# A change to a kernel

A Trainium2 kernel in raw Bass. Each change is traced through the code before it is run; then its result is given, and at the end why.

## The inputs

The reference program's inputs, by name, type and shape:

~~~text
x: float32 [8, 100, 512]
ctx_1024: float32 [8, 722, 512]
L0_xattn_Wq: float32 [512, 512]
L0_xattn_bq: float32 [512]
L0_xattn_Wk: float32 [512, 512]
L0_xattn_bk: float32 [512]
L0_xattn_Wv: float32 [512, 512]
L0_xattn_bv: float32 [512]
L0_xattn_Wo: float32 [512, 512]
L0_xattn_bo: float32 [512]
L0_ffn_theta: float32 [512, 512]
L0_ffn_phi: float32 [512, 512]
L0_ffn_theta_noise: float32 [512, 512]
L0_ffn_phi_noise: float32 [512, 512]
~~~

## The kernel

This version passes the check below. Parts that the changes do not touch are left out, as marked.

~~~python
from contextlib import ExitStack
import concourse.bass as bass
from concourse import mybir
F32 = mybir.dt.float32
BF16 = mybir.dt.bfloat16
F16 = mybir.dt.float16
I32 = mybir.dt.int32
ALU = mybir.AluOpType
ACT = mybir.ActivationFunctionType
AX = mybir.AxisListType.X
AXY = mybir.AxisListType.XY
P = 128
# ... lines 13 to 22 stand in the diff
SUM_TOL = 1e-5
# ... lines 24 to 30 stand in the diff
    for _ in range(lead):
        next(w, None)
    for _ in a:
        for _ in range(every):
            next(w, None)
    for _ in w:
        pass
def build_kernel(nc, x, ctx_in, Wq, bq, Wk, bk, Wv, bv, Wo, bo, theta, phi, theta_noise, phi_noise, out):
    B, L, D = x.shape
    N = 722
    H = 16
    DH = D // H
    DC = D // P
    G = H // DC
    HH = H // 2
    NH = 2 * B
    NP = CK * KC
    HALF = N // 2
    SCALE = float(DH) ** -0.5
    NCAND = 8 * PIECES
    cuts = [N * i // PIECES for i in range(PIECES + 1)]
    assert D == DC * P and tuple(ctx_in.shape[2:]) == (KC, DC, CK)
    PHASES = range(-1, NH + 2)
    def units_of(i):
        return [(i, 0, HH)] if i < NH - 1 else [(i, 0, G), (i + 1, G, HH)]
# ... lines 56 to 98 left out
    with es:
        def sb(name, shape, dt=F32):
            return es.enter_context(nc.sbuf_tensor(name, shape, dt))
        def sem(name):
            return es.enter_context(nc.semaphore(name))
        wq, wo = sb("wq", [P, DC, D]), sb("wo", [P, DC, D])
        wk2, wv2 = sb("wk2", [P, 2, DC, D], F16), sb("wv2", [P, 2, DC, D], F16)
        wcos, wsin = sb("wcos", [P, DC, D]), sb("wsin", [P, DC, D])
        ctx_f = sb("ctx_f", [P, 3, DC, CK])
        ctx2 = sb("ctx2", [P, 2, DC, NP], F16)
        k_f = sb("k_f", [P, 2, HALF])
        ks = sb("ks", [P, 2, 2, N], F16)
        kst = sb("kst", [P, 3, HH, NP], F16)
        qn = sb("qn", [L, H, 3 * DH], F16)
        qst = sb("qst", [P, 2, H, L], F16)
        tt = sb("tt", [L, HH, 3], F16)
        t_rest = sb("t_rest", [L, 2, HH])
        v = sb("v", [P, 3, KC, D // 2])
        S = sb("S", [P, H, N])
        pT = sb("pT", [P, 3, 2, G * L])
        aT = sb("aT", [P, DC, L])
        xT = x2T = sb("xT", [P, DC, L])
        ident = sb("ident", [P, P])
        ident16 = sb("ident16", [P, L], F16)
        ones = sb("ones", [L, 1])
        bk_c, bv_c = sb("bk_c", [P, DC]), sb("bv_c", [P, DC])
# ... lines 125 to 129 left out
        q_f, x2n = sq[:, 0, :], sq[:, 1, :]
        cand = sb("cand", [L, HH, NCAND])
        dif, over = sb("dif", [L, HH, NCAND]), sb("over", [L, HH, NCAND], BF16)
        fold = sb("fold", [L, HH, 2 + NCAND // 2], BF16)
        tau = sb("tau", [L, 2, HH])
        f_sum, step_t, n_over, n_now = (sb(n, [L, HH]) for n in ("f_sum", "step_t", "n_over", "n_now"))
        zero, minus = sb("zero", [L, 1]), sb("minus", [L, 1])
        order_c, code, ranked = (sb(n, [1, HH]) for n in ("order_c", "code", "ranked"))
        ranked_i = sb("ranked_i", [1, HH], I32)
        again, againT = sb("again", [P, 32]), sb("againT", [P, 32])
        again_m = sb("again_m", [1, P // 32])
# ... lines 141 to 146 stand in the diff
        mask_row = over[:, :, :].rearrange("p g n -> p (g n)")[:, 0:N]
        s_flat = S[:, :, :].rearrange("p h n -> p (h n)")
        wk_f = s_flat[:, 0:DC * D].rearrange("p (c n) -> p c n", c=DC)
        wv_f = s_flat[:, HH * N:HH * N + DC * D].rearrange("p (c n) -> p c n", c=DC)
        v_flat = v[:, :, :, :].rearrange("p a k n -> p (a k n)")
        noise_c = v_flat[:, 0:DC * D].rearrange("p (c n) -> p c n", c=DC)
        ctx_first = s_flat[:, DC * D:DC * D + 3 * DC * CK].rearrange("p (k c n) -> p k c n", k=3, c=DC)
        noise_s = s_flat[:, HH * N + DC * D:HH * N + 2 * DC * D].rearrange("p (c n) -> p c n", c=DC)
        bq_r = att[0:1, :]
        turns = pT[:, :, :, :].rearrange("p a c n -> p (a c n)")[:, 0:DC * D].rearrange("p (c n) -> p c n", c=DC)
        ring2 = es.enter_context(nc.psum_tensor("ring2", [P, 2, 2, 512], F32))
        ring1 = es.enter_context(nc.psum_tensor("ring1", [P, 3, 512], F32))
        mix_bank = es.enter_context(nc.psum_tensor("mix_bank", [P, 512], F32))
        mix_ps, flag_ps = mix_bank[:, 0:L], mix_bank[0:1, P:P + HH]
        in_xq, in_xr, in_bias, in_bo = (sem(n) for n in ("in_xq", "in_xr", "in_bias", "in_bo"))
        in_ctx = [sem(f"in_ctx{n}") for n in range(3)]
        in_first = [sem(f"in_first{n}") for n in range(3)]
        kst_in = [sem(f"kst_in{n}") for n in range(2)]
# ... lines 165 to 173 stand in the diff
        mix_done, aT_ready = sem("mix_done"), sem("aT_ready")
        tau_ready, flag_ready, flag_sum, verified, tau_step, tau_split = (
            sem(n) for n in ("tau_ready", "flag_ready", "flag_sum", "verified", "tau_step", "tau_split"))
        step, fix, check_step = sem("step"), sem("fix"), sem("check_step")
        ln1_stat, ln1_sd, xn_ready = sem("ln1_stat"), sem("ln1_sd"), sem("xn_ready")
        ln2_stat, ln2_sd, x2n_ready = sem("ln2_stat"), sem("ln2_sd"), sem("x2n_ready")
        res_ready, x1_ready, sqsum_ready, root_ready, y_ready = (
            sem(n) for n in ("res_ready", "x1_ready", "sqsum_ready", "root_ready", "y_ready"))
        def seen1(key):
            return one[key] + 1
# ... lines 184 to 189 left out
        def _(sp):
            def weight(dst, src, done):
                sp.dma_start(dst, src.rearrange("(c p) n -> p c n", p=P)).then_inc(done, 16)
            def load_ctx(b, kc):
                n = KC * b + kc
                if 3 <= n < KC:
                    sp.dma_start(ctx_first[:, n - 3, :, :], ctx_in[b, :, kc, :, :]).then_inc(in_first[n - 3], 16)
                    return
                if n >= KC:
                    sp.wait_ge(ctx_lo_ready, n - 2 if n >= KC + 3 else n - 5)
                sp.dma_start(ctx_f[:, n % 3, :, :], ctx_in[b, :, kc, :, :]).then_inc(in_ctx[n % 3], 16)
            def load_xq(b):
                if b > 0:
                    sp.wait_ge(one_read, seen1(("xT", b - 1)))
                sp.dma_start(xq[:, :], x[b, :, :]).then_inc(in_xq, 16)
            def load_xr(b):
                if b > 0:
                    sp.wait_ge(x1_ready, b)
                sp.dma_start(xr[:, :], x[b, :, :]).then_inc(in_xr, 16)
            def stack_k(b, m):
                half = 2 * b + m // 2
                n = DC * b + m
                if half >= 3:
                    sp.wait_ge(two_full, two["st", half - 3, 1, KC // 2 - 1] + 1)
                sp.wait_ge(one_read, seen1(("k", b, m, 1)))
                for j in range(G):
                    rows, head = slice(DH * j, DH * (j + 1)), G * (m % 2) + j
                    for at in (0, 2 * DH):
                        sp.dma_start(kst[at:at + DH, half % 3, head, 0:N], ks[rows, n % 2, 0, :]).then_inc(kst_in[n % 2], 16)
                sp.wait_ge(k_lo_ready, k_use[b, m, 1] + 1)
                for j in range(G):
                    rows, head = slice(DH * j, DH * (j + 1)), G * (m % 2) + j
                    sp.dma_start(kst[DH:2 * DH, half % 3, head, 0:N], ks[rows, n % 2, 1, :]).then_inc(kst_in[n % 2], 16)
            def store(b):
                sp.wait_ge(y_ready, b + 1)
                sp.dma_start(out[b, :, :], att[:, :]).then_inc(stored, 16)
# ... lines 226 to 228 left out
            sp.dma_start(bq_r, bq.rearrange("(a n) -> a n", a=1)).then_inc(in_bias, 16)
            for dst, src in ((bk_c, bk), (bv_c, bv)):
                sp.dma_start(dst[:, :], src.rearrange("(m p) -> p m", p=P),
                             allow_slow_non_contiguous=True).then_inc(in_bias, 16)
            weight(wcos[:, :, :], theta, in_angle[0])
            weight(noise_c, theta_noise, in_angle[0])
            weight(wsin[:, :, :], phi, in_angle[1])
            weight(noise_s, phi_noise, in_angle[1])
            weight(wv_f, Wv, in_wv)
            stack_k(0, 0)
# ... lines 239 to 244 stand in the diff
                load_ctx(1, kc)
            for i in range(NH + 2):
# ... lines 247 to 270 left out
            sp.wait_ge(stored, 16 * B)
        @block.gpsimd
        def _(pool):
            pool.memset(ident[:, :], 0.0).then_inc(pool_const, 1)
            pool.wait_ge(pool_const, 1)
            pool.affine_select(out=ident[:, :], in_=ident[:, :], compare_op=ALU.not_equal, fill=1.0,
                               base=0, pattern=[[-1, P]], channel_multiplier=1).then_inc(pool_const, 1)
            pool.wait_ge(pool_const, 2)
            pool.tensor_scalar(ident16[:, :], ident[:, 0:L], 1.0, None, ALU.mult).then_inc(pool_const, 1)
            pool.wait_ge(pool_const, 3)
            pool.memset(ones[:, :], 1.0).then_inc(pool_const, 1)
            pool.wait_ge(pool_const, 4)
            pool.memset(one16[:, :], 1.0 / W_SCALE).then_inc(pool_const, 1)
# ... lines 284 to 292 stand in the diff
                pool.wait_ge(ctx_hi_ready, n + 1)
                pool.tensor_tensor(ctx2[:, 1, :, at], ctx_f[:, n % 3, :, :], ctx2[:, 0, :, at],
                                   ALU.subtract).then_inc(ctx_lo_ready, 1)
                pool.wait_ge(ctx_lo_ready, n + 1)
            def low_k(b, m, half):
                n, u = DC * b + m, k_use[b, m, half]
                at = slice(HALF * half, HALF * (half + 1))
                pool.wait_ge(one_read, seen1(("k", b, m, half)))
                pool.tensor_tensor(ks[:, n % 2, 1, at], k_f[:, u % 2, :], ks[:, n % 2, 0, at],
                                   ALU.subtract).then_inc(k_lo_ready, 1)
                pool.wait_ge(k_lo_ready, u + 1)
            def low_q(b):
                pool.wait_ge(one_read, seen1(("q", b)))
                pool.tensor_tensor(qn[:, :, 2 * DH:3 * DH], q_f.rearrange("p (h d) -> p h d", h=H),
                                   qn[:, :, 0:DH], ALU.subtract).then_inc(q_lo_ready, 1)
                pool.wait_ge(q_lo_ready, b + 1)
            def residual(b):
# ... lines 310 to 312 left out
                pool.tensor_tensor(xr[:, :], xr[:, :], bo_b[:, :], ALU.add).then_inc(res_ready, 1)
                pool.wait_ge(res_ready, b + 1)
            def attended_x(b):
                pool.wait_ge(one_read, seen1(("o", b)))
                if b > 0:
                    pool.wait_ge(y_ready, b)
                pool.tensor_tensor(x1[:, :], att[:, :], xr[:, :], ALU.add).then_inc(x1_ready, 1)
                pool.wait_ge(x1_ready, b + 1)
            def sum_squares(b):
                pool.wait_ge(one_read, seen1(("ffn", b, 1)))
                pool.tensor_tensor(sq[:, 1, :], sq[:, 0, :], sq[:, 1, :], ALU.add).then_inc(sqsum_ready, 1)
                pool.wait_ge(sqsum_ready, b + 1)
            def y_of(b):
                pool.wait_ge(root_ready, b + 1)
                pool.tensor_tensor(att[:, :], x1[:, :], sq[:, 0, :], ALU.add).then_inc(y_ready, 1)
                pool.wait_ge(y_ready, b + 1)
            def split_tau(i, u, lo, hi):
# ... lines 330 to 334 left out
                pool.tensor_scalar(value, tau[:, i % 2, lo:hi], -1.0 / T_SCALE, None, ALU.mult).then_inc(tau_step, 1)
                pool.wait_ge(tau_step, n + 1)
                pool.tensor_scalar(parts[:, :, 0], value, 1.0, None, ALU.mult).then_inc(tau_step, 1)
                pool.wait_ge(tau_step, n + 2)
                pool.tensor_tensor(rest, value, parts[:, :, 0], ALU.subtract).then_inc(tau_step, 1)
                pool.wait_ge(tau_step, n + 3)
                pool.tensor_scalar(parts[:, :, 1], rest, 1.0, None, ALU.mult).then_inc(tau_step, 1)
                pool.wait_ge(tau_step, n + 4)
                pool.tensor_tensor(parts[:, :, 2], rest, parts[:, :, 1], ALU.subtract).then_inc(tau_step, 1)
                pool.wait_ge(tau_step, n + 5)
                pool.sem_inc(tau_split, 1)
            pool.wait_ge(in_bias, 48)
            pool.tensor_scalar(bq_r, bq_r, W_SCALE, None, ALU.mult).then_inc(bq_ready, 1)
            pool.wait_ge(bq_ready, 1)
            pool.tensor_scalar(bq2[:, 0, :], bq_r, 1.0, None, ALU.mult).then_inc(bq_ready, 1)
            pool.wait_ge(bq_ready, 2)
            pool.tensor_tensor(bq2[:, 1, :], bq_r, bq2[:, 0, :], ALU.subtract).then_inc(bq_ready, 1)
            pool.wait_ge(bq_ready, 3)
            for i in PHASES:
                b, odd = divmod(i, 2)
                attended = 0 <= i - 1 < NH
                if odd:
# ... lines 357 to 360 left out
                        for unit in units_of(i - 1):
                            split_tau(i - 1, *unit)
# ... lines 363 to 371 stand in the diff
                    if b < B:
                        low_k(b, 2, 0)
# ... lines 374 to 377 left out
                    if 0 <= b - 2 < B:
                        y_of(b - 2)
# ... lines 380 to 387 stand in the diff
                    if b > 0:
                        residual(b - 1)
# ... lines 390 to 392 left out
        def _(pe):
            def slot1(key):
                n = one[key]
                if n >= 3:
                    pe.wait_ge(one_read, n - 2)
# ... lines 398 to 403 left out
            def three_terms(psum, lhs, w, done):
                for c in range(DC):
                    for n, (i, j) in enumerate(((0, 0), (0, 1), (1, 0))):
# ... lines 407 to 410 left out
                    yield
            def k_of(b, m, half):
                if m == 0 and b == 0 and half == 0:
                    pe.wait_ge(split_ready, 1)
                pe.wait_ge(ctx_lo_ready, KC * b + KC // 2 * (half + 1))
                psum = slot1(("k", b, m, half))[:, 0:HALF]
                yield from three_terms(psum, lambda c, i: wk2[:, i, c, m * P:(m + 1) * P],
                                       lambda c, j: ctx2[:, j, c, half * HALF:(half + 1) * HALF], one_full)
            def v_of(b, kc):
                if b == 0 and kc == 0:
                    pe.wait_ge(split_ready, 2)
                psum = slot1(("v", b, kc))[0:CK, :]
                yield from three_terms(psum, lambda c, i: ctx2[:, i, c, kc * CK:(kc + 1) * CK],
# ... lines 424 to 433 left out
            def q_of(b):
                if b == 0:
                    pe.wait_ge(in_wq, 16)
                    pe.wait_ge(bq_ready, 3)
                pe.wait_ge(one_read, seen1(("xT", b)))
# ... lines 439 to 455 left out
            def ffn_of(b):
# ... lines 457 to 459 left out
                if b == 0:
                    pe.wait_ge(ffn_w, 2)
                pe.wait_ge(one_read, seen1(("x2T", b)))
# ... lines 463 to 469 left out
            def sum_flags(i, u, lo, hi):
                pe.wait_ge(flag_ready, u + 1)
                if i > 0:
                    pe.wait_ge(aT_ready, 2 * i + lo // G)
# ... lines 474 to 476 left out
            def scores(i, heads):
                b, part = divmod(i, 2)
                for h in heads:
                    if h % G == 0:
                        n = DC * b + 2 * part + h // G
                        pe.wait_ge(kst_in[n % 2], 16 * 3 * G * (n // 2 + 1))
# ... lines 483 to 485 left out
                    for half in range(2):
                        last = nc.tensor.matmul(psum[0:L, half, 0:HALF], qst[0:3 * DH, b % 2, HH * part + h, :],
                                                kst[0:3 * DH, i % 3, h, half * HALF:(half + 1) * HALF],
                                                start=True, stop=True)
                    last.then_inc(two_full, 1)
                    yield
            def transpose_q(b):
                pe.wait_ge(q_lo_ready, b + 1)
                for part in range(2):
                    psum = slot2(("qT", b, part))
                    for h in range(HH):
                        last = nc.tensor.matmul(psum[0:3 * DH, h // G, (h % G) * L:(h % G + 1) * L],
                                                qn[:, HH * part + h, :], ident16[0:L, :], start=True, stop=True)
                    last.then_inc(two_full, 1)
                    yield
            def mix(i, g, c2):
                if c2 == 0:
                    pe.wait_ge(aT_ready, 2 * i + g)
                if g == 0 and i % 2 == 0:
                    pe.wait_ge(one_read, seen1(("v", i // 2, 2 * c2 + 1)))
                pe.wait_ge(two_read, seen2(("st", i, g, c2)))
                for c in range(2):
                    kc = 2 * c2 + c
                    for j in range(G):
                        last = nc.tensor.matmul(mix_ps[DH * j:DH * (j + 1), :],
                                                v[0:CK, i % 3, kc, DH * (G * g + j):DH * (G * g + j + 1)],
                                                pT[0:CK, st_unit(i, g, c2) % 3, c, j * L:(j + 1) * L],
                                                start=(kc == 0), stop=(kc == KC - 1))
                last.then_inc(mix_done, 1)
            def attend(i, u, lo, hi):
                b, part = divmod(i, 2)
                pe.wait_ge(tau_split, u + 1)
                pe.wait_ge(verified, u + 1)
                if i < 3:
                    pe.wait_ge(four_ready, i + 1)
                psum = slot2(("tau", u))
                for h in range(lo, hi):
                    last = nc.tensor.matmul(psum[96:99, h // G, (h % G) * L:(h % G + 1) * L], tt[:, h, :],
                                            ident16[0:L, :], start=True, stop=True)
                last.then_inc(two_full, 1)
                yield
                pe.wait_ge(two_read, seen2(("tau", u)))
                before = None
                for g in range(lo // G, hi // G):
                    for c2 in range(KC // 2):
                        psum = slot2(("st", i, g, c2))
                        for c in range(2):
                            kc = 2 * c2 + c
                            for j in range(G):
                                last = nc.tensor.matmul(psum[0:CK, c, j * L:(j + 1) * L],
                                                        kst[0:99, i % 3, G * g + j, kc * CK:(kc + 1) * CK],
                                                        qst[0:99, b % 2, HH * part + G * g + j, :],
                                                        start=True, stop=True)
                        last.then_inc(two_full, 1)
                        yield
                        if before:
                            mix(*before)
                            yield
                        before = (i, g, c2)
                mix(*before)
                yield
            def chain(*parts):
                for part in parts:
                    yield from part
            def run(steps, n):
                for _ in range(n):
                    next(steps, None)
            pe.wait_ge(pool_const, 6)
            for i in PHASES:
# ... lines 555 to 557 left out
                heads = scores(i + 1, range(HH)) if scored else iter(())
# ... lines 559 to 600 left out
        def _(act):
# ... lines 602 to 609 left out
            def k_of(b, m, half):
# ... lines 611 to 613 left out
                if n >= 2 and half == 0:
                    act.wait_ge(kst_in[n % 2], 16 * 3 * G * (n // 2))
                nc.scalar.activation(ks[:, n % 2, 0, at], src, ACT.Identity, bias=bk_c[:, m:m + 1],
                                     scale=1.0 / W_SCALE)
                if u >= 2:
                    act.wait_ge(k_lo_ready, u - 1)
                nc.scalar.activation(k_f[:, u % 2, :], src, ACT.Identity, bias=bk_c[:, m:m + 1],
                                     scale=1.0 / W_SCALE).then_inc(one_read, 1)
            def v_of(b, kc):
# ... lines 623 to 625 left out
                if kc == 0 and b == 0:
                    act.wait_ge(angle_step, 1)
                for part in range(2):
                    evicted = copy(v[0:CK, (2 * b + part) % 3, kc, :], src[0:CK, D // 2 * part:D // 2 * (part + 1)],
                                   scale=1.0 / W_SCALE)
# ... lines 631 to 636 stand in the diff
                    act.wait_ge(in_first[n - 3], 16)
                    src = ctx_first[:, n - 3, :, :]
                else:
# ... lines 640 to 642 left out
            def xT_of(b):
                copy(xT[:, :, :], full1(("xT", b))[:, 0:DC * L].rearrange("p (m l) -> p m l", m=DC))\
                    .then_inc(one_read, 1)
            def q_of(b):
# ... lines 647 to 651 left out
                heads = src.rearrange("p (h d) -> p h d", h=H)
                copy(qn[:, :, 0:DH], heads, scale=SCALE)
                copy(qn[:, :, DH:2 * DH], heads, scale=SCALE)
                copy(q_f, src, scale=SCALE).then_inc(one_read, 1)
            def qT_of(b):
                for part in range(2):
                    src = full2(("qT", b, part))[0:3 * DH, :, 0:G * L]
                    if b >= 2 and part == 0:
                        act.wait_ge(two_full, two["st", 2 * (b - 2) + 1, 1, KC // 2 - 1] + 1)
                    dst = qst[0:3 * DH, b % 2, HH * part:HH * (part + 1), :]
                    copy(dst.rearrange("p (a j) l -> p a (j l)", a=2), src).then_inc(two_read, 1)
            def o_of(b):
# ... lines 664 to 666 left out
                copy(att[:, :], src).then_inc(one_read, 1)
            def ln_sd(b, mv, sd, stat, done):
                act.wait_ge(stat, b + 1)
                nc.scalar.activation(sd[:, 0:1], mv[:, 1:2], ACT.Sqrt, bias=eps_t[:, :]).then_inc(done, 1)
            def x2T_of(b):
                copy(x2T[:, :, :], full1(("x2T", b))[:, 0:DC * L].rearrange("p (m l) -> p m l", m=DC))\
                    .then_inc(one_read, 1)
            def square(b, n):
                src = full1(("ffn", b, n))[0:L, :]
                if n == 0:
                    act.wait_ge(q_lo_ready, min(b + 3, B))
                if b > 0:
                    act.wait_ge(y_ready, b)
                nc.scalar.activation(sq[:, n, :], src, ACT.Square).then_inc(one_read, 1)
            def root(b):
                act.wait_ge(sqsum_ready, b + 1)
                nc.scalar.activation(sq[:, 0, :], sq[:, 1, :], ACT.Sqrt).then_inc(root_ready, 1)
# ... lines 684 to 690 stand in the diff
                     src[0:L, :, 0:HALF]).then_inc(two_read, 1)
            def mixed(i, g):
                act.wait_ge(mix_done, KC // 2 * (2 * i + g + 1))
                m = 2 * (i % 2) + g
                nc.scalar.activation(aT[:, m, :], mix_ps, ACT.Identity, bias=bv_c[:, m:m + 1]).then_inc(aT_ready, 1)
            def attend(i):
                b, part = divmod(i, 2)
                for u, lo, hi in units_of(i):
                    groups = slice(lo // G, hi // G)
                    src = full2(("tau", u))[96:99, groups, 0:G * L]
# ... lines 701 to 707 stand in the diff
                            n = st_unit(i, g, c2)
                            src = full2(("st", i, g, c2))[0:CK, :, 0:G * L]
# ... lines 710 to 712 left out
                            yield
                            if g == 1 and c2 == 0 and lo == 0:
                                mixed(i, 0)
                    mixed(i, hi // G - 1)
                yield
            def run(steps, n):
                for _ in range(n):
# ... lines 720 to 726 stand in the diff
            act.wait_ge(in_bias, 48)
            for i in PHASES:
# ... lines 729 to 731 left out
                if odd:
# ... lines 733 to 741 left out
                        xT_of(b + 1)
                    run(units, 2)
# ... lines 744 to 749 stand in the diff
                    if 0 <= b - 1 < B:
                        x2T_of(b - 1)
# ... lines 752 to 757 left out
                    for h in range(HH):
                        if scored:
# ... lines 760 to 765 stand in the diff
                        k_of(b, 2, 1)
                        k_of(b, 3, 0)
# ... lines 768 to 781 left out
                    run(units, 2)
                    if 0 < b < B:
# ... lines 784 to 792 stand in the diff
                        if h in (3, 7) and b < B:
                            v_of(b, (4 if b > 0 else 1) + h // 4)
# ... lines 795 to 803 left out
        def _(dve):
# ... lines 805 to 807 left out
            def counted(ins):
                ins.then_inc(step, 1)
# ... lines 810 to 815 left out
            def normalise(b, src, mv, sd, dst, sd_done, ready):
                dve.wait_ge(sd_done, b + 1)
                n = counted(nc.vector.reciprocal(sd[:, 1:2], sd[:, 0:1]))
                after(n)
                nc.vector.tensor_scalar(dst, src[:, :], mv[:, 0:1], sd[:, 1:2],
                                        ALU.subtract, ALU.mult).then_inc(ready, 1)
# ... lines 822 to 832 left out
            def thresholds(i, u, lo, hi, found):
                t, heads = tau[:, i % 2, lo:hi], slice(lo, hi)
# ... lines 835 to 841 left out
                for turn, ranks in enumerate(RANKS):
                    E = PIECES * ranks
                    after(n)
                    n = counted(nc.vector.tensor_tensor(
                        dif[:, heads, 0:E].rearrange("p g (n r) -> p g n r", r=ranks), pieces[:, :, :, 0:ranks],
                        t4.broadcast_to([L, W, PIECES, ranks]), ALU.subtract))
                    after(n)
                    n_mask = counted(nc.vector.tensor_scalar(over[:, heads, 0:E], dif[:, heads, 0:E], 0.0, None, ALU.is_ge))
                    n_dif = counted(nc.vector.tensor_scalar(dif[:, heads, 0:E], dif[:, heads, 0:E], 0.0, None, ALU.max))
                    after(n_mask)
                    n_fold = counted(nc.vector.tensor_tensor(fold[:, heads, 2:2 + E // 2], over[:, heads, 0:E // 2],
                                                             over[:, heads, E // 2:E], ALU.add))
                    after(n_dif)
                    counted(nc.vector.reduce_sum(f_sum[:, heads], dif[:, heads, 0:E], AX))
                    after(n_fold)
                    n_count = counted(nc.vector.reduce_sum(n_over[:, heads], fold[:, heads, 0:2 + E // 2], AX))
                    after(n_count)
                    n = counted(nc.vector.reciprocal(step_t[:, heads], n_over[:, heads]))
                    after(n)
                    n = counted(nc.vector.scalar_tensor_tensor(step_t[:, heads], f_sum[:, heads], -1.0, step_t[:, heads],
                                                               ALU.add, ALU.mult))
                    after(n)
                    last = nc.vector.scalar_tensor_tensor(t, step_t[:, heads], STRETCH[turn], t, ALU.mult, ALU.add)
# ... lines 865 to 868 left out
                marks = over[:, heads, :].rearrange("p g (n r) -> p g n r", r=8)
                counted(nc.vector.tensor_tensor(marks[:, :, :, 7:8], pieces[:, :, :, 7:8],
                                                t4.broadcast_to([L, W, PIECES, 1]), ALU.is_lt))
                n = counted(nc.vector.tensor_tensor(marks[:, :, :, 0:7], pieces[:, :, :, 0:7],
                                                    t4.broadcast_to([L, W, PIECES, 7]), ALU.is_ge))
                after(n)
                n = counted(nc.vector.tensor_tensor(fold[:, heads, 2:2 + NCAND // 2], over[:, heads, 0:NCAND // 2],
                                                    over[:, heads, NCAND // 2:NCAND], ALU.add))
                after(n)
                n = counted(nc.vector.reduce_sum(n_now[:, heads], fold[:, heads, :], AX))
# ... lines 879 to 912 stand in the diff
                row = S[0:L, bass.ds(number - 1 + HH * (i % 2), 1), :].rearrange("p a n -> p (a n)")
                dve.sem_clear(fix)
# ... lines 915 to 932 stand in the diff
                dve.wait_ge(fix, 1)
                nc.vector.tensor_scalar(tt[:, lo:hi, 0], t_rest[:, 0, lo:hi], 1.0, None, ALU.mult).then_inc(fix, 1)
                dve.wait_ge(fix, 2)
                nc.vector.tensor_tensor(t_rest[:, 1, lo:hi], t_rest[:, 0, lo:hi], tt[:, lo:hi, 0], ALU.subtract).then_inc(fix, 1)
                dve.wait_ge(fix, 3)
                nc.vector.tensor_scalar(tt[:, lo:hi, 1], t_rest[:, 1, lo:hi], 1.0, None, ALU.mult).then_inc(fix, 1)
                dve.wait_ge(fix, 4)
                nc.vector.tensor_tensor(tt[:, lo:hi, 2], t_rest[:, 1, lo:hi], tt[:, lo:hi, 1], ALU.subtract).then_inc(fix, 1)
                dve.wait_ge(fix, 5)
            def settle(i, u, lo, hi):
                dve.sem_clear(check_step)
                if hi - lo < HH:
                    nc.vector.memset(code[:, :], 0.0).then_inc(check_step, 1)
                    dve.wait_ge(check_step, 1)
                    dve.sem_clear(check_step)
                dve.wait_ge(flag_sum, u + 1)
                nc.vector.scalar_tensor_tensor(code[:, lo:hi], flag_ps[:, lo:hi], 0.5, order_c[:, lo:hi],
                                               ALU.is_gt, ALU.mult).then_inc(check_step, 1)
                dve.wait_ge(check_step, 1)
                nc.vector.max(ranked[:, :], code[:, :]).then_inc(check_step, 1)
                dve.wait_ge(check_step, 2)
# ... lines 954 to 970 stand in the diff
                dve.wait_ge(res_ready, B)
                dve.wait_ge(y_ready, B - 1)
                nc.vector.tensor_tensor(x1[:, :], ring1[0:L, one[key] % 3, :], xr[:, :], ALU.add).then_inc(x1_ready, 1)
                dve.wait_ge(x1_ready, B)
                dve.sem_inc(one_read, 1)
            def last_y():
                dve.wait_ge(one_read, seen1(("ffn", B - 1, 1)))
                nc.vector.tensor_tensor(sq[:, 1, :], sq[:, 0, :], sq[:, 1, :], ALU.add).then_inc(sqsum_ready, 1)
                dve.wait_ge(root_ready, B)
                dve.wait_ge(stored, 16 * (B - 1))
                nc.vector.tensor_tensor(att[:, :], x1[:, :], sq[:, 0, :], ALU.add).then_inc(y_ready, 1)
            def ln2_stats(b):
                dve.wait_ge(x1_ready, b + 1)
                stats(b, x1, st2, mv2, ln2_stat)
            def ln2_apply(b):
# ... lines 986 to 1007 stand in the diff
                dve.wait_ge(ctx_hi_ready, kc + 1)
                nc.vector.tensor_tensor(ctx2[:, 1, :, at], src, ctx2[:, 0, :, at], ALU.subtract).then_inc(ctx_lo_ready, 1)
            def split_weight(n, w2, w_f, loaded):
                dve.wait_ge(loaded, 16)
                nc.vector.tensor_scalar(w2[:, 0, :, :], w_f, W_SCALE, None, ALU.mult).then_inc(weight_step, 1)
                dve.wait_ge(weight_step, n + 1)
# ... lines 1014 to 1019 stand in the diff
            n = [counted(nc.vector.memset(again[:, :], 0.0)), counted(nc.vector.memset(zero[:, :], 0.0)),
                 counted(nc.vector.memset(fold[:, :, 0:2], TINY))][-1]
            after(n)
            ln1_stats(0)
            ln1_apply(0)
# ... lines 1025 to 1034 stand in the diff
                for h in range(HH):
                    found = maxes(i, h)
                    if i == NH - 1:
                        if h == 0:
                            ln2_stats(b - 1)
                        if h == 1:
                            settle(i - 1, *units_of(i - 1)[0])
# ... lines 1042 to 1048 stand in the diff
                        settle(i - 1, *units_of(i - 1)[0])
                    if h == 4 and odd and b >= 1:
                        ln2_stats(b - 1)
                    if h == 6 and odd and b >= 1:
                        ln2_apply(b - 1)
# ... lines 1054 to 1063 stand in the diff
            ln2_apply(B - 1)
            last_y()
_INS = ["x", "ctx_1024", "L0_xattn_Wq", "L0_xattn_bq", "L0_xattn_Wk", "L0_xattn_bk", "L0_xattn_Wv", "L0_xattn_bv",
        "L0_xattn_Wo", "L0_xattn_bo", "L0_ffn_theta", "L0_ffn_phi", "L0_ffn_theta_noise", "L0_ffn_phi_noise"]
def kernel(**inputs):
# ... lines 1069 to 1073 left out
    for name in _INS:
        a = np.asarray(inputs[name])
        if name == "ctx_1024":
            a = np.pad(a, ((0, 0), (0, CK * KC - a.shape[1]), (0, 0)))
            a = a.reshape(a.shape[0], KC, CK, -1, P).transpose(0, 4, 1, 3, 2)
# ... lines 1079 to 1085 left out
~~~

## The check

Each version is built for the chip and then run in the instruction-level simulator with its race detector on. The run must end, and the outputs must be finite and agree with the reference within bounds. A version can fail by a data race, a semaphore race, a deadlock, NaN or inf, wrong values, a read of memory that it has not written, or a refusal by the build. The simulator fills memory that was never written with NaN and refuses most reads of bytes that still belong to an earlier tile.

## Change 1, to the kernel above

~~~diff
--- before.py
+++ after.py
@@ -13,10 +13,8 @@
 CK = 121
 KC = 6
 TWO_PI = 6.283185307179586
-TWO_PI_HI = 6.28125
-TWO_PI_LO = TWO_PI - TWO_PI_HI
 ROUND = 1.5 * 2.0 ** 23
-PI_BELOW = 3.1415925
+TWO_PI_BELOW = 6.283185
 W_SCALE = 64.0
 T_SCALE = 4.0
 LN_EPS = 1e-5
@@ -24,7 +22,7 @@
 PIECES = 16
 RANKS = (2, 4, 6, 7)
 STRETCH = (1.15, 1.1, 1.0, 1.0)
-ROUNDS_MORE = 7
+ROUNDS_MORE = 14
 TINY = 2.0 ** -20
 SCRATCH = 2048
 def weave(a, w, every, lead=0):
@@ -141,6 +139,7 @@
         again_i = sb("again_i", [1, 1], I32)
         count, inv_count, new_sum, delta = (sb(n, [L, 1]) for n in ("count", "inv_count", "new_sum", "delta"))
         eps_t = sb("eps_t", [L, 1])
+        round_up, round_down = sb("round_up", [P, 1]), sb("round_down", [P, 1])
         st1, mv1, sd1 = sb("st1", [L, 6]), sb("mv1", [L, 2]), sb("sd1", [L, 2])
         st2, mv2, sd2 = sb("st2", [L, 6]), sb("mv2", [L, 2]), sb("sd2", [L, 2])
         relu_row = dif[:, :, :].rearrange("p g n -> p (g n)")[:, 0:N]
@@ -165,9 +164,10 @@
         in_wk, in_wq, in_wv, in_wo = (sem(n) for n in ("in_wk", "in_wq", "in_wv", "in_wo"))
         in_angle = [sem("in_theta"), sem("in_phi")]
         stored = sem("stored")
-        pool_const, dve_const, bq_ready, four_ready = (sem(n) for n in ("pool_const", "dve_const", "bq_ready", "four_ready"))
-        split_ready, weight_step, angle_step, angle_ready, ffn_w = (
-            sem(n) for n in ("split_ready", "weight_step", "angle_step", "angle_ready", "ffn_w"))
+        pool_const, dve_const, bq_ready, four_ready, four_in = (
+            sem(n) for n in ("pool_const", "dve_const", "bq_ready", "four_ready", "four_in"))
+        split_ready, weight_step, angle_step, turn_step, ffn_w = (
+            sem(n) for n in ("split_ready", "weight_step", "angle_step", "turn_step", "ffn_w"))
         two_full, two_read, one_full, one_read = (sem(n) for n in ("two_full", "two_read", "one_full", "one_read"))
         ctx_hi_ready, ctx_lo_ready, k_lo_ready, q_lo_ready = (
             sem(n) for n in ("ctx_hi_ready", "ctx_lo_ready", "k_lo_ready", "q_lo_ready"))
@@ -239,6 +239,9 @@
             stack_k(0, 1)
             load_xq(1)
             load_xr(0)
+            sp.wait_ge(four_ready, 1)
+            for n in (1, 2):
+                sp.dma_start(kst[96:99, n, :, :], kst[96:99, 0, :, :]).then_inc(four_in, 16)
             sp.dma_start(bo_b[:, :], bo.rearrange("(a n) -> a n", a=1).broadcast_to([L, D])).then_inc(in_bo, 16)
             weight(wo[:, :, :], Wo, in_wo)
             for kc in range(3):
@@ -284,9 +287,9 @@
             pool.wait_ge(pool_const, 5)
             pool.memset(kst[0:96, :, :, N:NP], 0.0).then_inc(pool_const, 1)
             pool.wait_ge(pool_const, 6)
-            def fours(n):
-                pool.memset(kst[96:99, n, :, :], T_SCALE).then_inc(four_ready, 1)
-                pool.wait_ge(four_ready, n + 1)
+            def fours():
+                pool.memset(kst[96:99, 0, :, :], T_SCALE).then_inc(four_ready, 1)
+                pool.wait_ge(four_ready, 1)
             def low_ctx(b, kc):
                 n = KC * b + kc
                 at = slice(CK * kc, CK * (kc + 1))
@@ -363,9 +366,10 @@
                     if b + 1 < B:
                         low_k(b + 1, 0, 1)
                         low_k(b + 1, 1, 1)
-                        low_q(b + 1)
-                    if i < 2:
-                        fours(i + 1)
+                        if b + 1 > 0:
+                            low_q(b + 1)
+                    if b < 0:
+                        fours()
                     if 0 <= b - 1 < B - 1:
                         sum_squares(b - 1)
                 else:
@@ -380,8 +384,6 @@
                     if b < B:
                         low_k(b, 3, 0)
                         low_k(b, 3, 1)
-                    if i < 2:
-                        fours(i + 1)
                     if b + 1 < B:
                         for kc in range(KC):
                             low_ctx(b + 1, kc)
@@ -631,6 +633,12 @@
                 evicted.then_inc(one_read, 1)
                 if b + 1 < B:
                     high_ctx(b + 1, kc)
+            def whole_turns(i, w):
+                act.wait_ge(angle_step, (1, 3)[i])
+                nc.scalar.activation(turns, w[:, :, :], ACT.Identity, bias=round_up[:, :],
+                                     scale=1.0 / TWO_PI).then_inc(turn_step, 1)
+                act.wait_ge(turn_step, 2 * i + 1)
+                nc.scalar.activation(turns, turns, ACT.Identity, bias=round_down[:, :]).then_inc(turn_step, 1)
             def high_ctx(b, kc):
                 n = KC * b + kc
                 if 3 <= n < KC:
@@ -684,7 +692,7 @@
             def score(i, h):
                 src = full2(("s", i, h))
                 if h == 0 and i == 1:
-                    act.wait_ge(angle_step, 7)
+                    act.wait_ge(angle_step, 2)
                 if h == 0 and i >= 2:
                     act.wait_ge(verified, i - 1)
                 copy(S[0:L, HH * (i % 2) + h, :].rearrange("p (a n) -> p a n", a=2),
@@ -701,7 +709,7 @@
                     dst = qst[96:99, b % 2, HH * part + lo:HH * part + hi, :]
                     copy(dst.rearrange("p (a j) l -> p a (j l)", a=(hi - lo) // G), src).then_inc(two_read, 1)
                     if i == 0:
-                        act.wait_ge(angle_ready, 1)
+                        act.wait_ge(angle_step, 4)
                     yield
                     for g in range(lo // G, hi // G):
                         for c2 in range(KC // 2):
@@ -720,7 +728,7 @@
                     next(steps, None)
             for dst, src, done in ((wk_f, Wk, in_wk), (wq[:, :, :], Wq, in_wq)):
                 act.dma_start(dst, src.rearrange("(c p) n -> p c n", p=P)).then_inc(done, 16)
-            act.wait_ge(dve_const, 1)
+            act.wait_ge(dve_const, 3)
             ln_sd(0, mv1, sd1, ln1_stat, ln1_sd)
             for kc in range(KC):
                 high_ctx(0, kc)
@@ -744,6 +752,8 @@
                     if 0 <= b - 1 < B:
                         ln_sd(b - 1, mv2, sd2, ln2_stat, ln2_sd)
                     run(units, 1)
+                    if b < 0:
+                        whole_turns(0, wcos)
                     if b + 1 < B:
                         q_of(b + 1)
                     run(units, 1)
@@ -760,6 +770,8 @@
                             score(i + 1, h)
                         if h == 3 and 0 <= b - 1 < B:
                             square(b - 1, 1)
+                    if b < 0:
+                        whole_turns(1, wsin)
                 else:
                     if b < B:
                         k_of(b, 2, 0)
@@ -784,9 +796,8 @@
                         v_of(b, 3)
                     run(units, 1)
                     if i == 2:
-                        for n, w in enumerate((wcos, wsin)):
-                            act.wait_ge(angle_ready, n + 1)
-                            nc.scalar.activation(w[:, :, :], w[:, :, :], ACT.Sin).then_inc(ffn_w, 1)
+                        for w in (wcos, wsin):
+                            nc.scalar.activation(w[:, :, :], w[:, :, :], ACT.Sin, scale=TWO_PI_BELOW).then_inc(ffn_w, 1)
                     for h in range(HH):
                         if scored:
                             score(i + 1, h)
@@ -879,34 +890,34 @@
                 after(n)
                 nc.vector.scalar_tensor_tensor(n_now[:, heads], n_now[:, heads], -float(PIECES), n_over[:, heads],
                                                ALU.add, ALU.min).then_inc(flag_ready, 1)
-            def newton(p, t, n, total):
-                nc.vector.tensor_scalar(mask_row, p, 0.0, None, ALU.is_gt, ALU.add,
-                                        accum_out=count[:, :]).then_inc(fix, 1)
-                dve.wait_ge(fix, n + 1)
-                nc.vector.reciprocal(inv_count[:, :], count[:, :]).then_inc(fix, 1)
-                dve.wait_ge(fix, n + 2)
-                nc.vector.scalar_tensor_tensor(delta[:, :], total, -1.0, inv_count[:, :],
-                                               ALU.add, ALU.mult).then_inc(fix, 1)
-                dve.wait_ge(fix, n + 3)
-                nc.vector.tensor_scalar(delta[:, :], delta[:, :], 0.0, None, ALU.max).then_inc(fix, 1)
-                dve.wait_ge(fix, n + 4)
-                nc.vector.tensor_tensor(t, t, delta[:, :], ALU.add).then_inc(fix, 1)
-                nc.vector.scalar_tensor_tensor(p, p, delta[:, :], zero[:, :].broadcast_to([L, N]),
-                                               ALU.subtract, ALU.max, accum_out=new_sum[:, :]).then_inc(fix, 1)
-                dve.wait_ge(fix, n + 6)
-                return n + 6
-            def unfinished(n):
+            def two_steps(t):
+                with dve.Fori(0, 2) as _:
+                    dve.sem_clear(fix)
+                    nc.vector.tensor_scalar(mask_row, relu_row, 0.0, None, ALU.is_gt, ALU.add,
+                                            accum_out=count[:, :]).then_inc(fix, 1)
+                    dve.wait_ge(fix, 1)
+                    nc.vector.reciprocal(inv_count[:, :], count[:, :]).then_inc(fix, 1)
+                    dve.wait_ge(fix, 2)
+                    nc.vector.scalar_tensor_tensor(delta[:, :], new_sum[:, :], -1.0, inv_count[:, :],
+                                                   ALU.add, ALU.mult).then_inc(fix, 1)
+                    dve.wait_ge(fix, 3)
+                    nc.vector.tensor_scalar(delta[:, :], delta[:, :], 0.0, None, ALU.max).then_inc(fix, 1)
+                    dve.wait_ge(fix, 4)
+                    nc.vector.tensor_tensor(t, t, delta[:, :], ALU.add).then_inc(fix, 1)
+                    nc.vector.scalar_tensor_tensor(relu_row, relu_row, delta[:, :], zero[:, :].broadcast_to([L, N]),
+                                                   ALU.subtract, ALU.max, accum_out=new_sum[:, :]).then_inc(fix, 1)
+                    dve.wait_ge(fix, 6)
+            def test_sums():
+                dve.sem_clear(fix)
                 nc.vector.tensor_scalar(again[0:L, 0:1], new_sum[:, :], 1.0 + SUM_TOL, None, ALU.is_gt).then_inc(fix, 1)
-                dve.wait_ge(fix, n + 1)
+                dve.wait_ge(fix, 1)
                 nc.vector.transpose(againT[:, :], again[:, :]).then_inc(fix, 1)
-                dve.wait_ge(fix, n + 2)
+                dve.wait_ge(fix, 2)
                 for q in range(P // 32):
                     nc.vector.reduce_max(again_m[0:1, q:q + 1], againT[32 * q:32 * q + 1, :], AX).then_inc(fix, 1)
-                n += 2 + P // 32
-                dve.wait_ge(fix, n)
+                dve.wait_ge(fix, 2 + P // 32)
                 nc.vector.reduce_max(again_i[:, :], again_m[:, :], AX).then_inc(fix, 1)
-                dve.wait_ge(fix, n + 1)
-                return dve.value_load(again_i[0:1, 0:1], min_val=0, max_val=1)
+                dve.wait_ge(fix, 3 + P // 32)
             def refine(i, number):
                 number = nc.s_assert_within(number, 1, HH, skip_runtime_bounds_check_because="inside If(number > 0)")
                 t = tau[:, i % 2, bass.ds(number - 1, 1)]
@@ -915,18 +926,15 @@
                 nc.vector.scalar_tensor_tensor(relu_row, row, t, zero[:, :].broadcast_to([L, N]),
                                                ALU.subtract, ALU.max, accum_out=new_sum[:, :]).then_inc(fix, 1)
                 dve.wait_ge(fix, 1)
-                n = newton(relu_row, t, 1, new_sum[:, :])
-                n = newton(relu_row, t, n, new_sum[:, :])
-                with dve.If(unfinished(n) > 0):
+                two_steps(t)
+                test_sums()
+                left = dve.value_load(again_i[0:1, 0:1], min_val=0, max_val=1)
+                with dve.If(left > 0):
                     with dve.Fori(0, ROUNDS_MORE) as _:
                         more = dve.value_load(again_i[0:1, 0:1], min_val=0, max_val=1)
                         with dve.If(more > 0):
-                            dve.sem_clear(fix)
-                            n = newton(relu_row, t, 0, new_sum[:, :])
-                            n = newton(relu_row, t, n, new_sum[:, :])
-                            n = newton(relu_row, t, n, new_sum[:, :])
-                            n = newton(relu_row, t, n, new_sum[:, :])
-                            unfinished(n)
+                            two_steps(t)
+                            test_sums()
             def split_again(i, lo, hi):
                 dve.sem_clear(fix)
                 nc.vector.tensor_scalar(t_rest[:, 0, lo:hi], tau[:, i % 2, lo:hi], -1.0 / T_SCALE, None, ALU.mult).then_inc(fix, 1)
@@ -954,17 +962,19 @@
                 nc.vector.tensor_copy(ranked_i[:, :], ranked[:, :]).then_inc(check_step, 1)
                 dve.wait_ge(check_step, 3)
                 first = dve.value_load(ranked_i[0:1, 0:1], min_val=0, max_val=HH)
+                with dve.If(first < 1):
+                    dve.sem_inc(verified, 1)
                 with dve.If(first > 0):
                     dve.wait_ge(tau_split, u + 1)
-                    refine(i, first)
-                    second = dve.value_load(ranked_i[0:1, 1:2], min_val=0, max_val=HH)
-                    with dve.If(second > 0):
-                        with dve.Fori(1, HH) as k:
-                            number = dve.value_load(ranked_i[0:1, bass.ds(k, 1)], min_val=0, max_val=HH)
-                            with dve.If(number > 0):
-                                refine(i, number)
+                    with dve.Fori(0, HH // 2) as pair:
+                        leading = dve.value_load(ranked_i[0:1, bass.ds(2 * pair, 1)], min_val=0, max_val=HH)
+                        with dve.If(leading > 0):
+                            with dve.Fori(0, 2) as k:
+                                number = dve.value_load(ranked_i[0:1, bass.ds(2 * pair + k, 1)], min_val=0, max_val=HH)
+                                with dve.If(number > 0):
+                                    refine(i, number)
                     split_again(i, lo, hi)
-                dve.sem_inc(verified, 1)
+                    dve.sem_inc(verified, 1)
             def last_x1():
                 key = ("o", B - 1)
                 dve.wait_ge(one_full, one[key] + 1)
@@ -986,22 +996,21 @@
                 if b > 0:
                     dve.wait_ge(root_ready, b)
                 normalise(b, x1, mv2, sd2, x2n, ln2_sd, x2n_ready)
-            def angles(i, w, noise, shift):
-                n = [6 * i]
-                def link(ins):
-                    ins.then_inc(angle_step, 1)
-                    n[0] += 1
-                    dve.wait_ge(angle_step, n[0])
+            def link(ins, n):
+                ins.then_inc(angle_step, 1)
+                dve.wait_ge(angle_step, n)
+            def add_noise(i, w, noise, shift):
                 dve.wait_ge(in_angle[i], 32)
-                link(nc.vector.scalar_tensor_tensor(w[:, :, :], w[:, :, :], shift, noise, ALU.add, ALU.add))
-                yield
-                link(nc.vector.tensor_scalar(turns, w[:, :, :], 1.0 / TWO_PI, ROUND, ALU.mult, ALU.add))
-                link(nc.vector.tensor_scalar(turns, turns, ROUND, None, ALU.subtract))
-                link(nc.vector.scalar_tensor_tensor(w[:, :, :], turns, -TWO_PI_HI, w[:, :, :], ALU.mult, ALU.add))
-                link(nc.vector.scalar_tensor_tensor(w[:, :, :], turns, -TWO_PI_LO, w[:, :, :], ALU.mult, ALU.add))
-                link(nc.vector.tensor_scalar(w[:, :, :], w[:, :, :], PI_BELOW, -PI_BELOW, ALU.min, ALU.max))
-                dve.sem_inc(angle_ready, 1)
-                yield
+                link(nc.vector.scalar_tensor_tensor(w[:, :, :], w[:, :, :], shift, noise, ALU.add, ALU.add), i + 1)
+            def part_turns(i, w):
+                dve.wait_ge(turn_step, 2 * i + 2)
+                link(nc.vector.scalar_tensor_tensor(w[:, :, :], w[:, :, :], 1.0 / TWO_PI, turns,
+                                                    ALU.mult, ALU.subtract), i + 3)
+            def low_q():
+                dve.wait_ge(one_read, seen1(("q", 0)))
+                heads = qn[:, :, :]
+                nc.vector.tensor_tensor(heads[:, :, 2 * DH:3 * DH], q_f.rearrange("p (h d) -> p h d", h=H),
+                                        heads[:, :, 0:DH], ALU.subtract).then_inc(q_lo_ready, 1)
             def low_ctx(kc):
                 at = slice(CK * kc, CK * (kc + 1))
                 src = ctx_f[:, kc, :, :] if kc < 3 else ctx_first[:, kc - 3, :, :]
@@ -1014,6 +1023,8 @@
                 nc.vector.scalar_tensor_tensor(w2[:, 1, :, :], w_f, W_SCALE, w2[:, 0, :, :],
                                                ALU.mult, ALU.subtract).then_inc(split_ready, 1)
             nc.vector.memset(eps_t[:, :], LN_EPS).then_inc(dve_const, 1)
+            nc.vector.memset(round_up[:, :], ROUND).then_inc(dve_const, 1)
+            nc.vector.memset(round_down[:, :], -ROUND).then_inc(dve_const, 1)
             nc.vector.memset(minus[:, :], -1.0).then_inc(dve_const, 1)
             for h in range(HH):
                 counted(nc.vector.memset(order_c[:, h:h + 1], h + 1.0))
@@ -1025,10 +1036,10 @@
             split_weight(0, wk2, wk_f, in_wk)
             for kc in range(KC):
                 low_ctx(kc)
-            cosine, sine = angles(0, wcos, noise_c, TWO_PI / 4), angles(1, wsin, noise_s, 0.0)
-            next(cosine)
-            next(cosine)
-            next(sine)
+            add_noise(0, wcos, noise_c, TWO_PI / 4)
+            add_noise(1, wsin, noise_s, 0.0)
+            part_turns(0, wcos)
+            low_q()
             split_weight(1, wv2, wv_f, in_wv)
             for i in range(NH):
                 b, odd = divmod(i, 2)
@@ -1042,7 +1053,7 @@
                         if h == G - 1:
                             ln2_apply(b - 1)
                             thresholds(i, *units_of(i)[0], found)
-                        if h == 5:
+                        if h == G:
                             settle(i, *units_of(i)[0])
                         continue
                     if h == 3 and i > 0:
@@ -1054,10 +1065,10 @@
                     if h == 4 and not odd and b + 1 < B:
                         ln1_stats(b + 1)
                 thresholds(i, *units_of(i)[-1], found)
+                if i == 0:
+                    part_turns(1, wsin)
                 if not odd and b + 1 < B:
                     ln1_apply(b + 1)
-                if i == 0:
-                    next(sine)
             settle(NH - 1, *units_of(NH - 1)[1])
             last_x1()
             ln2_stats(B - 1)
~~~

### Trace

1. Hunks in order.
- Constants: `TWO_PI_HI`, `TWO_PI_LO` and `PI_BELOW` go, `TWO_PI_BELOW` comes; `ROUNDS_MORE` goes 7 to 14.
- New SBUF tensors `round_up`, `round_down`, [P, 1] each.
- Semaphores: `four_in` and `turn_step` added, `angle_ready` removed.
- SP: waits `four_ready` 1, then copies `kst[96:99, 0]` to slots 1 and 2, incrementing `four_in`.
- Pool: `fours()` fills slot 0 only, called once; `low_q(0)` is dropped, as are the calls for slots 1 and 2.
- ACT: `whole_turns`; new values in the waits on `angle_step` and `dve_const`; Sin with a scale.
- DVE: `newton` becomes a `Fori` in `two_steps`; `test_sums`; nested loops in `settle`; `verified` incremented in each of two `If`s.
- DVE: `add_noise`, `part_turns`, `low_q`; two memsets; a new prologue order; settle at `h == G`.

2. New bias operands. `round_up` and `round_down` are written by the second and third increments of `dve_const`, all from the strict-FIFO DVE. ACT's `act.wait_ge(dve_const, 3)` precedes any `whole_turns`. The `minus` memset makes the count 4, and it comes after these three. The operands are legal per-partition biases on 128 partitions. This closes.

3. `turns` and `angle_step`. DVE gives 1 (add_noise 0), 2 (add_noise 1), 3 (`part_turns(0)`, i+3) and 4 (`part_turns(1)`). ACT's `whole_turns(0)` waits 1, raises `turn_step` to 1, waits on it, then raises it to 2. `part_turns(0)` waits 2. `whole_turns(1)` waits `angle_step` 3 before overwriting `turns`, so the read is over. It brings `turn_step` to 4, which `part_turns(1)` awaits. `turns` aliases pT; `attend(0)` waits `angle_step` 4 before its first pT write. This closes.

4. Does Sin at i == 2 still wait for both angle tensors, with `angle_ready` gone? ACT passes `act.wait_ge(angle_step, 4)` inside `attend(0)`, which belongs to phase 1, since `attended = 0 <= i - 1 < NH`. That covers wcos and wsin before phase 2. Range: the rounded quotient minus the whole turns is at most 0.5 in size, times 6.283185 gives 3.1415925, under pi. The Trainium skill gives ACTIVATE as func(scale*in+bias) with a single rounding for the affine step, so adding 1.5*2^23 leaves an integer. This closes.

5. Aliases of noise. `noise_c` lies in v, and ACT's first v eviction waits `angle_step` 1, which is add_noise 0. `noise_s` lies in the second half of S; `score(1, 0)` now waits `angle_step` 2, which is add_noise 1, its only reader. This closes.

6. `low_q` on DVE. It waits for `one_read` of ("q", 0), then raises `q_lo_ready` to 1; Pool supplies 2 onward for b >= 1. Pool's second increment needs ACT's q_of(1), which follows PE's q_of(1), itself in a later phase than `transpose_q(0)` with its wait for 1. No mixing of the increments shows. Both inputs start at partition 0. New dependence: `split_weight(1)` now stands behind ACT's q_of(0). PE's `v_of(0, 0)` waits `split_ready` 2; the order of PE's steps in phase -1 is left out, so nothing is concluded there.

7. Refinement. In `two_steps` the increments after the clear are 1, 2, 3, 4, then two more, and `dve.wait_ge(fix, 6)` drains them before the next clear. In `test_sums`: 1, 2, four reduces to 6, then 7 = 3 + P // 32. Each clear follows a completed wait on the same queue. In `settle`, `first < 1` and `first > 0` are exclusive, so `verified` rises once per unit. With HH = 8, `pair` 0..3 and `k` 0..1 cover entries 0..7; `max` sorts them in descending order, so a zero leader ends the pair. Two steps per round with 14 rounds against four with 7 keeps the total at 28. The move of settle to `h == G` comes one head after thresholds at `h == G - 1`; its wait is on `flag_sum`, which depends on that unit's flags. This closes on the printed code.

8. The fours. Old code: `if i < 2: fours(i + 1)` in the odd branch (i = -1, 1) and the even branch (i = 0) gave fours(0), fours(1), fours(2), each with one increment, so `four_ready` ended at 3. `fours(n)` then waited n + 1, which matches exactly three increments and no other source.
New code: `if b < 0: fours()` in the odd branch. b = -1 only at i = -1, so there is one call and `four_ready` ends at 1. SP's two copies increment `four_in`, to 32, and not `four_ready`.

9. Who consumes these? PE's `attend`, outside every hunk, still reads:
`if i < 3:` / `pe.wait_ge(four_ready, i + 1)`.
- i = 0: waits 1, met by Pool's memset.
- i = 1: waits 2. The value stays 1.
- i = 2: would wait 3.
Could a left-out line raise `four_ready`? Left-out lines are unchanged, and in the passing code an extra increment would let slot waits pass early, while three increments serve exactly the waits 1, 2 and 3. The printed increments now total one. No printed line waits on `four_in`, the semaphore that would tell of slots 1 and 2.

10. Consequence. B is at least 1, so NH = 2B >= 2 and `attend(1)` exists. PE stops in phase 2 at its wait for `four_ready` 2. ACT then waits for ever in `full2(("tau", u))` for that unit, DVE later starves for scores, and SP never gets its final `stored` count of 16 * B. Nothing after the stop can raise the semaphore: Pool's only call lies in phase -1 and SP's copies count elsewhere.

11. Does something fail earlier? The SP copy reads slot 0 after `sp.wait_ge(four_ready, 1)` and writes partitions 96..98 of slots 1 and 2. Score matmuls read `kst[0:3 * DH]`, 0..95 with DH = 32, and `stack_k` also stays below 96, so those bytes do not meet. The reader that could race with the copies is `attend(1)`'s `kst[0:99, 1, ...]`, which is never reached. SP's own wait is met in phase -1 after Pool's low_k of (0, 1, 1), whose inputs come from PE and ACT work not dependent on the later SP loads printed here.

12. Weighing. The fault certain on every schedule is `attend(1)` waiting for `four_ready` 2 when only one increment remains. The missing wait on `four_in` is a second fault, hidden behind the first. The angle and refinement rewrites close on the printed lines. The forecast is a hang.

Verdict before the run: it deadlocks (chance of passing: 4 in 100).

### Result

The version deadlocked.

~~~text
DeadlockException: Deadlock detected!
simulate(): machine quiescent with 19 timeline(s) still parked — deadlock:
  core 0 I-1954: parked on SemWait { wait: SyncWait { sync_type: semaphore, id: 122, ant_name: Some("four_ready"), wait_mode: sem_ge_imm, wait_value: Some(2), wait_reg: None }, receive_overhead_ns: 12 }
  core 0 I-212: parked on SemWait { wait: SyncWait { sync_type: semaphore, id: 134, ant_name: Some("ctx_lo_ready"), wait_mode: sem_ge_imm, wait_value: Some(14), wait_reg: None }, receive_overhead_ns: 0 }
  core 0 I-6061: parked on SemWait { wait: SyncWait { sync_type: semaphore, id: 129, ant_name: Some("two_full"), wait_mode: sem_ge_imm, wait_value: Some(36), wait_reg: None }, receive_overhead_ns: 8 }
  core 0 I-799: parked on SemWait { wait: SyncWait { sync_type: semaphore, id: 133, ant_name: Some("ctx_hi_ready"), wait_mode: sem_ge_imm, wait_value: Some(14), wait_reg: None }, receive_overhead_ns: 35 }
  core 0 I-8397: parked on SemWait { wait: SyncWait { sync_type: semaphore, id: 149, ant_name: Some("ln1_sd"), wait_mode: sem_ge_imm, wait_value: Some(3), wait_reg: None }, receive_overhead_ns: 7 }
[cut]
~~~

## Trying a fix

Steps 8 and 9 found it: the first parked line, `four_ready` at 2, is PE's wait in `attend(1)`; only one increment remains. Slots 1 and 2 now come from SP's two copies, so PE must await both through `four_in`, at 32.

~~~diff
--- before.py
+++ after.py
@@ -519,6 +519,8 @@
                 pe.wait_ge(tau_split, u + 1)
                 pe.wait_ge(verified, u + 1)
-                if i < 3:
-                    pe.wait_ge(four_ready, i + 1)
+                if i == 0:
+                    pe.wait_ge(four_ready, 1)
+                if i == 1:
+                    pe.wait_ge(four_in, 32)
                 psum = slot2(("tau", u))
                 for h in range(lo, hi):
~~~

Pool's single memset meets the wait for slot 0, and the two copies bring `four_in` to exactly 32, its full total, so no partial count is mistaken for a landed copy. PE takes `attend(2)` after `attend(1)`, so slot 2 is covered too. What remains is code past the old stop: the nested refinement loops and the Sin range on later phases. Both close on the printed lines, so a pass is likely. Chance of passing: 88 in 100.

The patched version passed the check.

The pass confirms that the wait for 32 is met and that the kept hunks meet the check together; no hunk was tested alone, and the patched version was not run on a chip. The patch cures the fault. It keeps the whole change, though `attend(1)` also waits for the copy into slot 2, which `attend(2)` reads first. One semaphore per slot would avoid that.

The try was wrong to place the nested refinement loops as a whole past the old stop. In `attend`, `pe.wait_ge(verified, u + 1)` stands before the wait on `four_ready`, so PE parked at `four_ready` 2 only after DVE's `settle` had raised `verified` for units 0 and 1. Only the later units lay past the stop, and the messages do not show which branches of `settle` ran.

## Why change 1 failed

The rule comes from the code: a wait needs increments that add up to at least its value. Before the change each `fours(n)` filled slot n and raised the semaphore that PE awaited for that slot, so one count both met the wait and ordered the read. A chip would hang as well, since the Trainium skill's hang page lists unsatisfiable semaphore waits as a cause.

The trace in hindsight. The forecast was right, by the right cause. Steps 8 to 10 decided it.

Step 10 is wrong at "DVE later starves for scores": the message parks an instruction on `ln1_sd` 3, a semaphore that ACT's `ln_sd` raises and that DVE's `normalise` awaits as `sd_done`, so DVE most likely stopped for ACT's third standard deviation.

Step 11 is incomplete where it names `attend(1)` as the one reader that could race with the copies: `attend(2)` reads the copied slot 2 too, and was likewise never reached.

Steps 3 to 7 rested partly on left-out lines, as step 6 said of PE's order in phase -1. The deadlock settles nothing about values; the patched version shows that the kept angle and refinement code meets the check.

The second fault named in step 12, the missing wait on `four_in`, is mended in the patched version by the same edit.

To carry over. When a change moves part of a producer's work to another engine and semaphore, recount the increments left on the old semaphore against every unchanged wait on it, and check that each first read of the moved data is ordered after its new completion, by the reader's own wait on that semaphore or by an earlier wait that the read follows.
